# A change to a kernel

A Trainium2 kernel in raw Bass. Each change is traced through the code before it is run; then its result is given, and at the end why.

## The inputs

The reference program's inputs, by name, type and shape:

~~~text
x: float32 [32, 128, 512]
ctx_2048: float32 [32, 128, 512]
mask_BxS2_bk0: bool [32, 128]
L0_attn_wq: float32 [512, 512]
L0_attn_wk: float32 [512, 512]
L0_attn_wv: float32 [512, 512]
L0_attn_wout: float32 [512, 512]
L0_attn_lambda_q1: float32 [64]
L0_attn_lambda_q2: float32 [64]
L0_attn_lambda_k1: float32 [64]
L0_attn_lambda_k2: float32 [64]
L0_attn_subln_weight: float32 [128]
L0_ffn_gate_weight: float32 [128, 512]
L0_ffn_gate_up_proj: float32 [48, 384, 512]
L0_ffn_down_proj: float32 [48, 512, 192]
L0_ffn_old_to_new: int32 [128]
~~~

## The kernel

This version passes the check below. Parts that the changes do not touch are left out, as marked.

~~~python
import math
from contextlib import ExitStack
import numpy as np
import concourse.bass as bass
from concourse import mybir
FP32 = mybir.dt.float32
FP32R = mybir.dt.float32r
BF16 = mybir.dt.bfloat16
I32 = mybir.dt.int32
U8 = mybir.dt.uint8
ALU = mybir.AluOpType
ACT = mybir.ActivationFunctionType
AX = mybir.AxisListType
P = 128
NB = 32
DM = 512
KC = DM // P
NH2 = 8
HALF = 64
NF = HALF // 2
H = NH2 // 2
M = 128
NEXP = 128
E = 48
INTER = 192
CAP = 192
HS = CAP // 2
T = NB * P
EPS = 1e-5
INV_SCALING = float(P) ** 0.5
XSCALE = float(DM) ** -0.5
LAMBDA_INIT = 0.8 - 0.6 * math.exp(-0.3 * 12)
BIG = 1e30
TOKEN = DM + E
ROW = TOKEN + 1
SLOTS = CAP * E
SPARE = 2 * P
class Batch:
    def __init__(self, pair, off, limit):
        self.pair, self.off, self.limit = pair, off, limit
        self.parity = off % 2
        self.half = pair + off // 2
        self.index = 2 * pair + off
    def exists(self):
        return not isinstance(self.pair, int) or 0 <= self.index < self.limit
    def first(self):
        return isinstance(self.pair, int) and self.index == 0
    def is_(self, n):
        return isinstance(self.pair, int) and self.index == n
    def back(self, n):
        return Batch(self.pair, self.off - n, self.limit)
    def next(self):
        return Batch(self.pair, self.off + 1, self.limit)
class Steps:
    def __init__(self, sem, names):
        self.sem, self.names = sem, names.split()
    def after(self, b, name):
        return len(self.names) * b.index + self.names.index(name) + 1
def moved(b, per_batch):
    return b.half * (16 * per_batch) + 16 * per_batch
def decoder_layer(nc, x, ctx_rows, ctx_t, mask, weights, lambdas, subln, gate, gate_up, down_proj,
                  old_to_new, cos_sin, out):
    records = nc.dram_tensor("slot_records", (SLOTS, ROW), FP32, kind="Internal").ap()
    stack = ExitStack()
    with stack:
        def sb(name, shape, dt=FP32):
            return stack.enter_context(nc.sbuf_tensor(name, shape, dt))
        def sem(name):
            return stack.enter_context(nc.semaphore(name))
        w_raw = sb("w_raw", [P, 2, KC, DM])
        w_high = sb("w_high", [P, 4, KC, DM], FP32R)
        w_low = sb("w_low", [P, 4, KC, DM], FP32R)
        W_Q, W_K, W_V, W_OUT = range(4)
# ... lines 74 to 110 left out
        v_sb = sb("v_sb", [P, 2, DM])
        neg_max = sb("neg_max", [P, 2, H])
        neg_max_s = sb("neg_max_s", [P, 2, H])
        probs = sb("probs", [P, 2, H, P])
# ... lines 115 to 150 left out
        row = sb("row", [P, 2, ROW])
        xn3_t = sb("xn3_t", [P, KC, P])
        logits = sb("logits", [P, E])
        top8 = sb("top8", [P, 8])
# ... lines 155 to 157 left out
        lexp = sb("lexp", [P, E])
        lexp_chosen = sb("lexp_chosen", [P, E])
        wsum = sb("wsum", [P, 1])
        winv = sb("winv", [P, 1])
        taken = sb("taken", [P, E])
        pos = sb("pos", [P, E])
        fits = sb("fits", [P, E])
        address = sb("address", [P, E])
        key = sb("key", [P, E])
        slot8 = sb("slot8", [P, 8])
        slot_idx = sb("slot_idx", [P, 2, 8], I32)
        gu_sb = sb("gu_sb", [P, 2, KC, 2 * INTER])
        dn_both = sb("dn_both", [P, 2, 2 * DM])
        dn_sb, dn2_sb = dn_both[:, :, 0:DM], dn_both[0:INTER - P, :, DM:2 * DM]
        assert 2 * (INTER - P) == P
        blank = dn_both[:, :, :].rearrange("p e n -> p (e n)")[:, 0:2 * ROW].rearrange("p (q n) -> p q n", q=2)
        slot_table = sb("slot_table", [P, E * 2], I32)
        scatter_idx = sb("scatter_idx", [P, 2, 2], I32)
        rows = w_raw[:, :, :, :].rearrange("p a c n -> p (a c n)")[:, 0:4 * ROW]\
            .rearrange("p (e h n) -> p e h n", e=2, h=2)
        weight_of = [sb("weight_even", [P, 2]), sb("weight_odd", [P, 2])]
        PART = (P, CAP - P)
        def part(h):
            return slice(h * P, h * P + PART[h])
        def split_buffers(w):
            flat = w[:, :, :, :].rearrange("p m c n -> p (m c n)")
            at = 0
            for parts, *shape in ((P, 2, KC, 2 * INTER), (P, 2, KC, CAP), (P, 2, 1, DM), (P, 2, 1, DM),
                                  (P, 2, 1, CAP), (P, 2, 1, CAP)):
                size = int(np.prod(shape))
                yield flat[0:parts, at:at + size].rearrange("p (e c n) -> p e c n", e=2, c=shape[1])
                at += size
        gu_high, rows_high, dn_high, dn2_both, h1_high, h2_twice = split_buffers(w_high)
        gu_low, rows_low, dn_low, _, h1_low, h2_rest = split_buffers(w_low)
        dn2_high, dn2_low = dn2_both[0:INTER - P], dn2_both[INTER - P:P]
        h2_high, h2_again, h2_low = h2_twice[0:INTER - P], h2_twice[INTER - P:P], h2_rest[0:INTER - P]
        silu1 = sb("silu1", [P, CAP])
        silu2 = sb("silu2", [INTER - P, CAP])
        h1 = sb("h1", [P, CAP])
        h2 = sb("h2", [INTER - P, CAP])
        y = qk_both[:, :].rearrange("p (e h n) -> p e h n", e=2, h=2)
        ps = stack.enter_context(nc.psum_tensor("ps", [P, 8, DM], FP32))
        bank_ta, bank_tb = ps[:, 0, :], ps[:, 1, :]
        banks_qk = ps[:, 2:4, :]
        bank_r = ps[:, 4, :]
        xscore_ps, logit_ps = bank_r[:, 0:M], bank_r[:, M:M + E]
        count_ps = bank_r[:, 2 * M:2 * M + 2 * E]
        bank_o = ps[:, 5, :]
        banks_s = ps[:, 6:8, :]
        bank_v = ps[:, 6, :]
        def blocks(bank):
            return bank.rearrange("p (c n) -> p c n", n=P)
        s_blank = sem("constants_filled")
        s_made = sem("constants_made")
        d_w = [sem(f"weights_loaded{m}") for m in range(4)]
        s_rope = sem("rope_table_loaded")
        s_split_a = sem("weights_high_made")
        s_split_v = sem("weights_low_made")
        s_late = sem("late_weights_loaded")
        once = Batch(0, 0, 1)
        setup_v = Steps(sem("setup_by_vector"), "prod sum old new gap lambda gate absent")
        setup_t = Steps(sem("setup_by_tensor"), "gate")
        setup_a = Steps(sem("setup_by_scalar"), "exp")
# ... lines 221 to 238 left out
        att_t = Steps(sem("attend_tensor"), "scores diffT pv")
        hds_t = Steps(sem("heads_tensor"), "headsT")
        hds_a = Steps(sem("heads_scalar"), "headsT high")
        att_o = Steps(sem("attend_tensor_project"), "proj")
        att_a = Steps(sem("attend_scalar"), "exp diffT square")
        att_v = Steps(sem("attend_vector"), "max negmax inv coef weighted diff sqmean heads")
        att_l = Steps(sem("attend_vector_low"), "low")
        att_p = Steps(sem("attend_pool"), "rstd")
        crs_v = Steps(sem("cross_vector"), "x1 stats aggr eps normed kept score max shifted")
        crs_b = Steps(sem("cross_vector_bias"), "bias")
        crs_p = Steps(sem("cross_pool"), "rstd")
        crs_t = Steps(sem("cross_tensor"), "xT scores probsT readout")
        crs_a = Steps(sem("cross_scalar"), "xT exp probsT")
        out_v = Steps(sem("readout_vector"), "inv coef x2 stats aggr eps normed")
        out_p = Steps(sem("readout_pool"), "rstd")
        rte_t = Steps(sem("route_tensor"), "xT logits counts")
        rte_a = Steps(sem("route_scalar"), "xT exp")
        rte_v = Steps(sem("route_vector"), "logits top8 rest chosen negmax pos taken")
        slt_v = Steps(sem("slots_vector"), "wsum winv fits weights addr key slot8 slots token")
        d_gu = [sem("gate_up_loaded0"), sem("gate_up_loaded1")]
        d_dn = [sem("down_loaded0"), sem("down_loaded1")]
        d_rows = [sem("rows_loaded0"), sem("rows_loaded1")]
        d_add = [sem("outputs_added0"), sem("outputs_added1")]
        gup_t = Steps(sem("gate_up_tensor"), "first second")
        gup_a = Steps(sem("gate_up_scalar"), "silu1 silu2 high1 high2 again")
        gup_v = Steps(sem("gate_up_vector"), "h1 h2 low1 low2")
        wgu_a = Steps(sem("gate_up_weights_scalar"), "high")
        wgu_v = Steps(sem("gate_up_weights_vector"), "low")
        wdn_a = Steps(sem("down_weights_scalar"), "high high2")
        wdn_v = Steps(sem("down_weights_vector"), "low low2")
        ffn_t = Steps(sem("rows_tensor"), "rowsT0 rowsT1")
        ffn_a = Steps(sem("rows_scalar"), "high0 high1")
        ffn_v = Steps(sem("rows_vector"), "low0 low1")
        ffn_w = Steps(sem("rows_vector_kept"), "tokens weight")
        dwn_t = Steps(sem("down_tensor"), "y0 y1")
        dwn_i = Steps(sem("down_vector_index"), "index")
        dwn_v = Steps(sem("down_vector"), "y1")
        dwn_a = Steps(sem("down_scalar"), "y0")
        def raw(m):
            if m == 2:
                return gu_sb[:, :, :, :].rearrange("p e c n -> p (e c n)")[:, 0:KC * DM]\
                    .rearrange("p (c n) -> p c n", c=KC)
            return w_raw[:, m % 3, :, :]
        block = stack.enter_context(nc.Block())
        SKEW = {"norm": 0, "project": 1, "attend": 2, "cross": 3, "route": 4, "slots": 5}
        PAIRS, FIRST, LAST = (NB + 6) // 2, 4, NB // 2 - 1
        def turns(eng, turn, after_first=None):
            def trip(pair):
                for j in range(2):
                    turn({k: Batch(pair, j - s, NB) for k, s in SKEW.items()})
                    if after_first and isinstance(pair, int) and 2 * pair + j == 0:
                        after_first()
            for pair in range(FIRST):
                trip(pair)
            with eng.Fori(FIRST, LAST) as pair:
                trip(pair)
            for pair in range(LAST, PAIRS):
                trip(pair)
        ESKEW = {"gather": 0, "turn": 1, "up": 2, "down": 3}
        EPAIRS, EFIRST, ELAST = (E + 4) // 2, 3, E // 2
        def expert_turns(eng, turn):
            def trip(pair):
                for j in range(2):
                    turn({k: Batch(pair, j - s, E) for k, s in ESKEW.items()})
            for pair in range(EFIRST):
                trip(pair)
            with eng.Fori(EFIRST, ELAST) as pair:
                trip(pair)
            for pair in range(ELAST, EPAIRS):
                trip(pair)
        LOW_PIECES, HIGH_PIECES = 4, 2
        s_paced = {nc.vector.engine: sem("vector_paced"), nc.gpsimd.engine: sem("pool_paced"),
                   nc.scalar.engine: sem("scalar_paced")}
        def settled(eng):
            eng.sem_inc(s_paced[eng.engine], 1)
        @block.sync
        def _(sp):
            def load_first():
                for m in range(3):
                    sp.dma_start(raw(m), weights[m * P:(m + 1) * P, :, :]).then_inc(d_w[m], 16)
                    if m == 0:
                        sp.dma_start(rope_tab[:, :, :], cos_sin).then_inc(s_rope, 16)
                load_x(Batch(0, 1, NB))
            def load_late():
                for n in range(4):
                    sp.dma_start(lam_in[:, n, :], lambdas[n].partition_broadcast(P)).then_inc(s_late, 16)
                sp.dma_start(subln_sb[:, :], subln.rearrange("(p o) -> p o", o=1)).then_inc(s_late, 16)
                sp.dma_start(o2n_i[:, :], old_to_new.rearrange("(p o) -> p o", o=1)).then_inc(s_late, 16)
                sp.dma_start(gate_sb[:, :], gate).then_inc(s_late, 16)
                sp.dma_start(mask_sb[:, :], mask.partition_broadcast(P)).then_inc(s_late, 16)
                sp.wait_ge(s_split_v, 1)
                sp.dma_start(raw(3), weights[3 * P:4 * P, :, :]).then_inc(d_w[3], 16)
            def load_gate_up(e):
                if e.back(2).exists():
                    sp.wait_ge(wgu_v.sem, wgu_v.after(e.back(2), "low"))
                sp.dma_start(gu_sb[:, e.parity, :, :], gate_up[bass.ds(e.index * P, P), :, :])\
                  .then_inc(d_gu[e.parity], 16)
            def load_down(e):
                if e.back(2).exists():
                    sp.wait_ge(wdn_v.sem, wdn_v.after(e.back(2), "low2"))
                sp.dma_start(dn_sb[:, e.parity, :], down_proj[bass.ds(e.index * INTER, P), :])\
                  .then_inc(d_dn[e.parity], 16)
                sp.dma_start(dn2_sb[:, e.parity, :], down_proj[bass.ds(e.index * INTER + P, INTER - P), :])\
                  .then_inc(d_dn[e.parity], 16)
            def load_rows(e):
                if e.back(2).exists():
                    sp.wait_ge(ffn_t.sem, ffn_t.after(e.back(2), "rowsT1"))
                    sp.wait_ge(ffn_w.sem, ffn_w.after(e.back(2), "weight"))
                sp.dma_start(rows[:, e.parity, 0, :], records[bass.ds(e.index * CAP, P), :])\
                  .then_inc(d_rows[e.parity], 16)
                sp.dma_start(rows[0:PART[1], e.parity, 1, :], records[bass.ds(e.index * CAP + P, PART[1]), :])\
                  .then_inc(d_rows[e.parity], 16)
            def load_experts():
                sp.wait_ge(s_split_v, 3)
                sp.wait_ge(s_spare, 16)
                sp.wait_ge(s_empty, 16 * LOW_PIECES)
                sp.wait_ge(s_empty_high, 16 * HIGH_PIECES)
                for off in range(2):
                    load_gate_up(Batch(0, off, E))
                    load_down(Batch(0, off, E))
            by_rank = records.rearrange("(e r) n -> r e n", r=CAP)
            def fill_low(g):
                n = E // LOW_PIECES
                sp.wait_ge(s_blank_rec, 1)
                sp.dma_start(by_rank[0:P, g * n:(g + 1) * n, :], blank[:, 0:1, :].to_broadcast([P, n, ROW]))\
                  .then_inc(s_empty, 16)
            def fill_high(g):
                n = E // HIGH_PIECES
                source = blank[g * (CAP - P):(g + 1) * (CAP - P), 1:2, :]
                sp.dma_start(by_rank[P:CAP, g * n:(g + 1) * n, :],
                             source.to_broadcast([CAP - P, n, ROW])).then_inc(s_empty_high, 16)
            def load_x(n):
                if n.back(2).exists():
                    sp.wait_ge(ln1_a.sem, ln1_a.after(n.back(2), "normed"))
                sp.dma_start(x_ln[:, n.parity, :], x[bass.ds(n.index * P, P), :])\
                  .then_inc(d_xln[n.parity], 16)
# ... lines 375 to 425 left out
        def _(pool):
# ... lines 427 to 448 left out
            def turn(b):
                n, p, a, c, o, s = (b[k] for k in ("norm", "project", "attend", "cross", "route", "slots"))
                def scatter(*ks):
                    for k in ks:
                        pool.indirect_dma_start(
                            out=records,
                            out_offset=bass.IndirectOffsetOnAxis(ap=slot_idx[:, s.parity, k:k + 1], axis=0),
                            in_=row[:, s.parity, :], in_offset=None,
                            bounds_check=SLOTS - 1, oob_is_err=False)\
                            .then_inc(d_last[k] if s.is_(NB - 1) else d_slot[s.parity], 16)
                def scale(steps, ready, b_, rstd, mv):
                    if b_.exists():
                        pool.wait_ge(ready.sem, ready.after(b_, "eps"))
                        pool.tensor_tensor(rstd[:, :], mv[:, 1:2], neg_half[:, 0:1], ALU.pow).then_inc(steps.sem, 1)
                def scatter_ready():
                    pool.wait_ge(slt_v.sem, slt_v.after(s, "token"))
                    settled(pool)
# ... lines 466 to 497 left out
                if p.exists():
# ... lines 499 to 501 left out
                    pool.tensor_tensor(qk_rot[:, 0:NH2, 1, :], qk_cos[:, 0:NH2, 1, :], qk_sin[:, 0:NH2, 0, :],
                                       ALU.add).then_inc(rope_p.sem, 1)
                if early:
                    scatter(4, 5)
# ... lines 506 to 516 left out
            def expert_turn(b):
                d = b["down"]
                if d.exists():
# ... lines 520 to 525 left out
                    for h in range(2):
                        pool.indirect_dma_start(
# ... lines 528 to 530 left out
                            bounds_check=T + SPARE - 1, oob_is_err=True,
                            compute_op=ALU.add).then_inc(d_add[d.parity], 16)
            for par in range(2):
                pool.wait_ge(d_x2[par], 16 * NB // 2)
            expert_turns(pool, expert_turn)
        @block.scalar
        def _(act):
            def copy(dst, src, steps, scale=None):
                if scale is None:
                    act.activation(dst, src, ACT.Copy).then_inc(steps.sem, 1)
                else:
                    act.activation(dst, src, ACT.Copy, scale=scale).then_inc(steps.sem, 1)
            def split(m):
                act.wait_ge(d_w[m], 16)
                act.activation(w_high[:, m, :, :], raw(m), ACT.Copy).then_inc(s_split_a, 1)
            def turn(b):
                n, p, a, c, r = (b[k] for k in ("norm", "project", "attend", "cross", "route"))
# ... lines 548 to 565 left out
                if a.exists():
# ... lines 567 to 569 left out
                    for s in range(2):
                        for h in range(H):
                            last = act.activation(probs[:, s, h, :], blocks(banks_s[:, s, :])[:, h, :], ACT.Exp,
                                                  bias=neg_max_s[:, s, h:h + 1], scale=INV_SCALING,
                                                  accum_out=prob_sum[:, s, h:h + 1])
                    last.then_inc(att_a.sem, 1)
                if r.exists():
                    act.wait_ge(rte_t.sem, rte_t.after(r, "xT"))
# ... lines 578 to 596 left out
                if a.exists():
# ... lines 598 to 600 left out
                    for h in range(H):
                        last = act.activation(squares[:, h, :], blocks(bank_o)[:, h, :], ACT.Square,
                                              accum_out=sq_sum[:, h:h + 1])
                    last.then_inc(att_a.sem, 1)
                if c.exists():
                    act.wait_ge(crs_t.sem, crs_t.after(c, "probsT"))
                    copy(xprobs_t[:, :], bank_ta[:, 0:P], crs_a)
                if p.exists():
                    act.wait_ge(prj_t.sem, prj_t.after(p, "v"))
                    if p.back(2).exists():
                        act.wait_ge(att_t.sem, att_t.after(p.back(2), "pv"))
                    copy(v_sb[:, p.parity, :], bank_v, prj_a)
                if p.exists():
                    act.wait_ge(prj_t.sem, prj_t.after(p, "qT"))
                    if p.back(1).exists():
                        act.wait_ge(att_t.sem, att_t.after(p.back(1), "scores"))
                    copy(q_t[:, :, :], blocks(bank_tb), prj_a)
                    act.wait_ge(prj_t.sem, prj_t.after(p, "kT"))
                    copy(k_t[:, :, :], blocks(bank_ta), prj_a)
                if r.exists():
                    act.wait_ge(rte_v.sem, rte_v.after(r, "negmax"))
                    if r.back(1).exists():
                        act.wait_ge(slt_v.sem, slt_v.after(r.back(1), "wsum"))
                    act.activation(lexp[:, :], logits[:, :], ACT.Exp, bias=lneg_max[:, :])\
                        .then_inc(rte_a.sem, 1)
                if p.first():
                    act.wait_ge(s_late, 16 * 8)
                    act.wait_ge(setup_v.sem, setup_v.after(once, "sum"))
                    act.activation(lam_exp[:, :], lam_sum[:, :], ACT.Exp).then_inc(setup_a.sem, 1)
                if a.first():
                    split(3)
            split(0)
            turns(act, turn)
            def expert_turn(b):
                t, u, d = b["turn"], b["up"], b["down"]
                if t.exists():
                    act.wait_ge(d_gu[t.parity], moved(t, 1))
                    if t.back(2).exists():
                        act.wait_ge(gup_t.sem, gup_t.after(t.back(2), "second"))
                    copy(gu_high[:, t.parity, :, :], gu_sb[:, t.parity, :, :], wgu_a)
                if u.exists():
                    act.wait_ge(gup_t.sem, gup_t.after(u, "first"))
                    if u.back(1).exists():
                        act.wait_ge(gup_v.sem, gup_v.after(u.back(1), "h2"))
                    act.activation(silu1[:, :], ps[:, 2, 0:CAP], ACT.Silu).then_inc(gup_a.sem, 1)
                    act.wait_ge(gup_t.sem, gup_t.after(u, "second"))
                    act.activation(silu2[:, :], ps[0:INTER - P, 3, 0:CAP], ACT.Silu).then_inc(gup_a.sem, 1)
                if t.exists():
                    for h in range(2):
                        act.wait_ge(ffn_t.sem, ffn_t.after(t, f"rowsT{h}"))
                        if t.back(2).exists():
                            act.wait_ge(gup_t.sem, gup_t.after(t.back(2), "second"))
                        copy(rows_high[:, t.parity, :, part(h)],
                             ps[:, h, 0:KC * PART[h]].rearrange("p (c n) -> p c n", c=KC), ffn_a)
                if u.exists():
                    if u.back(2).exists():
                        act.wait_ge(dwn_t.sem, dwn_t.after(u.back(2), "y1"))
                    for h, dst, name in ((h1, h1_high, "h1"), (h2, h2_high, "h2")):
                        act.wait_ge(gup_v.sem, gup_v.after(u, name))
                        copy(dst[:, u.parity, 0, :], h[:, :], gup_a)
                    copy(h2_again[:, u.parity, 0, :], h2[:, :], gup_a)
                if d.exists():
                    act.wait_ge(dwn_t.sem, dwn_t.after(d, "y0"))
                    act.wait_ge(ffn_w.sem, ffn_w.after(d, "weight"))
                    if d.back(2).exists():
                        act.wait_ge(d_add[d.back(2).parity], moved(d.back(2), 2))
                    copy(y[:, d.parity, 0, :], ps[:, 4, :], dwn_a, scale=weight_of[d.parity][:, 0:1])
                if u.exists():
                    act.wait_ge(d_dn[u.parity], moved(u, 2))
                    if u.back(2).exists():
                        act.wait_ge(dwn_t.sem, dwn_t.after(u.back(2), "y1"))
                    copy(dn_high[:, u.parity, 0, :], dn_sb[:, u.parity, :], wdn_a)
                    copy(dn2_high[:, u.parity, 0, :], dn2_sb[:, u.parity, :], wdn_a)
            expert_turns(act, expert_turn)
        @block.vector
        def _(dve):
            def split(m):
                dve.wait_ge(s_split_a, m + 1)
                dve.tensor_tensor(w_low[:, m, :, :], raw(m), w_high[:, m, :, :].bitcast(FP32), ALU.subtract)\
                    .then_inc(s_split_v, 1)
            def setup_attention():
                dve.wait_ge(s_late, 16 * 8)
                dve.tensor_tensor(lam_prod[:, :, :], lam_in[:, 0:2, :], lam_in[:, 2:4, :], ALU.mult)\
                    .then_inc(setup_v.sem, 1)
                dve.wait_ge(setup_v.sem, setup_v.after(once, "prod"))
# ... lines 686 to 697 left out
            def setup_router():
                dve.memset(taken[:, :], 0.0)
                dve.wait_ge(setup_t.sem, setup_t.after(once, "gate"))
                dve.tensor_copy(gate_new[:, :, :], ps[:, 7, 0:KC * E]
                                .rearrange("p (c e) -> p c e", c=KC)).then_inc(setup_v.sem, 1)
                dve.tensor_scalar(absent_bias[:, :], ps[:, 7, KC * E:(KC + 1) * E], -1.0, BIG,
                                  ALU.add, ALU.mult).then_inc(setup_v.sem, 1)
                dve.wait_ge(setup_v.sem, setup_v.after(once, "absent"))
            def turn(b):
                n, p, a, c, r, s = (b[k] for k in ("norm", "project", "attend", "cross", "route", "slots"))
                def sum_of_chosen():
                    dve.wait_ge(rte_a.sem, rte_a.after(s, "exp"))
                    dve.scalar_tensor_tensor(lexp_chosen[:, :], lexp[:, :], 1.0, chosen[:, :],
                                             ALU.mult, ALU.mult, accum_out=wsum[:, :]).then_inc(slt_v.sem, 1)
                def fit():
                    dve.wait_ge(slt_v.sem, slt_v.after(s, "wsum"))
                    dve.reciprocal(winv[:, :], wsum[:, :]).then_inc(slt_v.sem, 1)
                    dve.scalar_tensor_tensor(fits[:, :], pos[:, :], float(CAP), chosen[:, :],
                                             ALU.is_lt, ALU.mult).then_inc(slt_v.sem, 1)
                def weigh():
                    dve.wait_ge(slt_v.sem, slt_v.after(s, "winv"))
                    dve.tensor_scalar(row[:, s.parity, DM:TOKEN], lexp_chosen[:, :], winv[:, :], None,
                                      ALU.mult).then_inc(slt_v.sem, 1)
                    dve.tensor_tensor(address[:, :], slot_base[:, :], pos[:, :], ALU.subtract).then_inc(slt_v.sem, 1)
                def make_key():
                    dve.wait_ge(slt_v.sem, slt_v.after(s, "addr"))
                    dve.tensor_tensor(key[:, :], address[:, :], fits[:, :], ALU.mult).then_inc(slt_v.sem, 1)
                def take_top():
                    dve.wait_ge(slt_v.sem, slt_v.after(s, "key"))
                    settled(dve)
                    dve.max(slot8[:, :], key[:, :]).then_inc(slt_v.sem, 1)
                def make_index():
                    dve.wait_ge(slt_v.sem, slt_v.after(s, "slot8"))
                    if s.back(2).exists():
                        dve.wait_ge(d_slot[s.back(2).parity], moved(s.back(2), 8))
                    dve.tensor_scalar(slot_idx[:, s.parity, :], slot8[:, :], -1.0, float(SLOTS),
                                      ALU.mult, ALU.add).then_inc(slt_v.sem, 1)
                def give_token():
                    dve.tensor_scalar_add(row[:, s.parity, TOKEN:ROW].bitcast(I32),
                                          token_ids[:, bass.ds(s.index, 1)], 0.0).then_inc(slt_v.sem, 1)
# ... lines 738 to 751 left out
                if r.exists():
                    dve.wait_ge(out_v.sem, out_v.after(r, "inv"))
                    dve.tensor_scalar(xcoef[:, :], xneg_max[:, :], BIG, xinv[:, :],
                                      ALU.is_lt, ALU.mult).then_inc(out_v.sem, 1)
                if s.exists() and not s_first:
                    fit()
                if r.exists():
# ... lines 759 to 762 left out
                    dve.scalar_tensor_tensor(x2[:, r.parity, :], bank_r, xcoef[:, :], x1[:, r.parity, :],
                                             ALU.mult, ALU.add).then_inc(out_v.sem, 1)
                if s.exists() and not s_first:
                    weigh()
# ... lines 767 to 806 left out
                if r.exists():
# ... lines 808 to 810 left out
                    dve.tensor_scalar(row[:, r.parity, 0:DM], x2[:, r.parity, :], mv3[:, 0:1], rstd3[:, :],
                                      ALU.subtract, ALU.mult).then_inc(out_v.sem, 1)
                if n.exists():
                    dve.wait_ge(d_xln[n.parity], moved(n, 1))
# ... lines 815 to 839 left out
                if n.exists():
                    dve.wait_ge(ln1_p.sem, ln1_p.after(n, "rstd"))
                    dve.scalar_tensor_tensor(shift1[:, :], mv1[:, 0:1], -1.0, rstd1[:, :],
                                             ALU.mult, ALU.mult).then_inc(ln1.sem, 1)
                if c.exists():
                    dve.wait_ge(crs_v.sem, crs_v.after(c, "stats"))
# ... lines 846 to 856 left out
                if c.exists():
                    if c.back(1).exists():
                        dve.wait_ge(crs_v.sem, crs_v.after(c.back(1), "score"))
                    dve.tensor_scalar(mask_bias[:, :], mask_row, -1.0, BIG, ALU.add, ALU.mult).then_inc(crs_b.sem, 1)
                    dve.wait_ge(crs_p.sem, crs_p.after(c, "rstd"))
                    if c.back(1).exists():
                        dve.wait_ge(crs_t.sem, crs_t.after(c.back(1), "xT"))
                    dve.tensor_scalar(xn2[:, :], x1[:, c.parity, :], mv2[:, 0:1], rstd2[:, :],
                                      ALU.subtract, ALU.mult).then_inc(crs_v.sem, 1)
                if a.exists():
                    dve.wait_ge(att_v.sem, att_v.after(a, "weighted"))
                    if a.back(1).exists():
                        dve.wait_ge(att_t.sem, att_t.after(a.back(1), "diffT"))
                    for h in range(H):
                        last = dve.scalar_tensor_tensor(diff[:, h, :], probs[:, 0, h, :], coef[:, 0, h:h + 1],
                                                        weighted[:, h, :], ALU.mult, ALU.add)
                    last.then_inc(att_v.sem, 1)
                def rotary(buf, i):
                    qk = banks_qk.rearrange("p a (g f) -> p (a g) f", f=NF)
                    dve.tensor_tensor(
                        buf[:, :, :, :].rearrange("p g r f -> p (g r) f"), qk,
                        rope_tab[:, i:i + 1, :].to_broadcast([P, 4 * NH2, NF]), ALU.mult).then_inc(rope.sem, 1)
                if p.first():
                    dve.wait_ge(s_rope, 16)
# ... lines 881 to 886 left out
                if r.exists():
# ... lines 888 to 890 left out
                    if r.back(1).exists():
                        dve.wait_ge(rte_a.sem, rte_a.after(r.back(1), "exp"))
                    dve.tensor_tensor(logits[:, :], logit_ps, absent_bias[:, :], ALU.add).then_inc(rte_v.sem, 1)
                if c.exists():
                    dve.wait_ge(crs_t.sem, crs_t.after(c, "scores"))
                    dve.tensor_tensor(xscore_kept[:, :], xscore_ps, mask_row, ALU.mult).then_inc(crs_v.sem, 1)
                if r.exists():
                    dve.wait_ge(rte_v.sem, rte_v.after(r, "logits"))
# ... lines 899 to 931 left out
                if r.exists():
                    dve.wait_ge(rte_t.sem, rte_t.after(r, "counts"))
                    dve.tensor_tensor(pos[:, :], count_ps[:, 0:E], taken[:, :], ALU.add).then_inc(rte_v.sem, 1)
                    dve.wait_ge(rte_v.sem, rte_v.after(r, "pos"))
                    dve.tensor_tensor(taken[:, :], count_ps[:, E:2 * E], taken[:, :], ALU.add).then_inc(rte_v.sem, 1)
                if a.exists():
                    dve.wait_ge(att_a.sem, att_a.after(a, "square"))
                    dve.tensor_scalar(sq_mean[:, :], sq_sum[:, :], 1.0 / P, EPS, ALU.mult, ALU.add)\
                        .then_inc(att_v.sem, 1)
                if a.exists():
# ... lines 942 to 944 left out
                    dve.tensor_tensor(heads[:, :, :], blocks(bank_o),
                                      rstd_h[:, :].unsqueeze(2).to_broadcast([P, H, P]), ALU.mult)\
                                          .then_inc(att_v.sem, 1)
                if p.first():
                    setup_attention()
                if a.first():
                    split(3)
                if c.first():
                    setup_router()
            turns(dve, turn, lambda: split(0))
            def left_by(dst, src, high):
                return dve.tensor_tensor(dst, src, high.bitcast(FP32), ALU.subtract)
            def expert_turn(b):
                t, u, d = b["turn"], b["up"], b["down"]
                if t.exists():
                    dve.wait_ge(wgu_a.sem, wgu_a.after(t, "high"))
                    if t.back(2).exists():
                        dve.wait_ge(gup_t.sem, gup_t.after(t.back(2), "second"))
                    left_by(gu_low[:, t.parity, :, :], gu_sb[:, t.parity, :, :],
                            gu_high[:, t.parity, :, :]).then_inc(wgu_v.sem, 1)
                if d.exists():
                    dve.wait_ge(ffn_w.sem, ffn_w.after(d, "tokens"))
                    if d.back(2).exists():
                        dve.wait_ge(d_add[d.back(2).parity], moved(d.back(2), 2))
                    dve.tensor_scalar_add(scatter_idx[:, d.parity, :],
                                          slot_table[:, bass.ds(2 * d.index, 2)], 0.0).then_inc(dwn_i.sem, 1)
                if u.exists():
                    dve.wait_ge(gup_a.sem, gup_a.after(u, "silu1"))
                    if u.back(1).exists():
                        dve.wait_ge(gup_v.sem, gup_v.after(u.back(1), "low2"))
                        dve.wait_ge(gup_a.sem, gup_a.after(u.back(1), "again"))
                    dve.tensor_tensor(h1[:, :], silu1[:, :], ps[:, 2, CAP:2 * CAP], ALU.mult).then_inc(gup_v.sem, 1)
                    dve.wait_ge(gup_a.sem, gup_a.after(u, "silu2"))
                    dve.tensor_tensor(h2[:, :], silu2[:, :], ps[INTER - P:P, 3, 0:CAP], ALU.mult)\
                        .then_inc(gup_v.sem, 1)
                if t.exists():
                    for h in range(2):
                        dve.wait_ge(ffn_a.sem, ffn_a.after(t, f"high{h}"))
                        if t.back(2).exists():
                            dve.wait_ge(gup_t.sem, gup_t.after(t.back(2), "second"))
                        left_by(rows_low[:, t.parity, :, part(h)],
                                ps[:, h, 0:KC * PART[h]].rearrange("p (c n) -> p c n", c=KC),
                                rows_high[:, t.parity, :, part(h)]).then_inc(ffn_v.sem, 1)
                if u.exists():
                    if u.back(2).exists():
                        dve.wait_ge(dwn_t.sem, dwn_t.after(u.back(2), "y1"))
                    dve.wait_ge(gup_a.sem, gup_a.after(u, "high1"))
                    left_by(h1_low[:, u.parity, 0, :], h1[:, :], h1_high[:, u.parity, 0, :]).then_inc(gup_v.sem, 1)
                    dve.wait_ge(gup_a.sem, gup_a.after(u, "high2"))
                    if u.first():
                        dve.memset(h2_rest[INTER - P:P].bitcast(FP32), 0.0)
                    left_by(h2_low[:, u.parity, 0, :], h2[:, :], h2_high[:, u.parity, 0, :]).then_inc(gup_v.sem, 1)
                if d.exists():
                    dve.wait_ge(dwn_t.sem, dwn_t.after(d, "y1"))
                    dve.wait_ge(ffn_w.sem, ffn_w.after(d, "weight"))
                    dve.tensor_scalar(y[0:PART[1], d.parity, 1, :], ps[0:PART[1], 5, :],
                                      weight_of[d.parity][0:PART[1], 1:2], None, ALU.mult).then_inc(dwn_v.sem, 1)
                if u.exists():
                    dve.wait_ge(wdn_a.sem, wdn_a.after(u, "high"))
                    left_by(dn_low[:, u.parity, 0, :], dn_sb[:, u.parity, :], dn_high[:, u.parity, 0, :])\
                        .then_inc(wdn_v.sem, 1)
                    dve.wait_ge(wdn_a.sem, wdn_a.after(u, "high2"))
                    left_by(dn2_low[:, u.parity, 0, :], dn2_sb[:, u.parity, :],
                            dn2_high[:, u.parity, 0, :]).then_inc(wdn_v.sem, 1)
# ... lines 1009 to 1022 left out
        def _(pe):
            def gate_columns():
                pe.wait_ge(setup_v.sem, setup_v.after(once, "new"))
                for c in range(KC):
                    pe.matmul(ps[:, 7, c * E:(c + 1) * E], gate_sb[:, c * P:(c + 1) * P], is_new[:, :],
                              start=True, stop=True)
                pe.matmul(ps[:, 7, KC * E:(KC + 1) * E], ones[:, :], is_new[:, :],
                          start=True, stop=True).then_inc(setup_t.sem, 1)
            def transpose4(bank, src):
                for c in range(KC):
                    last = pe.transpose(blocks(bank)[:, c, :], src(c), ident[:, :])
                return last
            def product(dst, left, right, n=KC):
                for c in range(n):
                    last = pe.matmul(dst, left(c), right(c), start=(c == 0), stop=(c == n - 1))
                return last
            def product_r(dst, high, low, m, first):
                if first:
                    pe.wait_ge(s_split_v, m + 1)
                parts = [(high, w_high), (high, w_low), (low, w_high)]
                for n, (left, right) in enumerate(parts):
                    for c in range(KC):
                        last = pe.matmul(dst, left[:, c, :], right[:, m, c, :], start=(n == 0 and c == 0),
                                         stop=(n == 2 and c == KC - 1))
                    yield last
            def turn(b):
# ... lines 1049 to 1056 left out
                if a.exists():
# ... lines 1058 to 1061 left out
                    for h in range(H):
                        for s in range(2):
                            half = slice(s * HALF, (s + 1) * HALF)
                            last = pe.matmul(blocks(banks_s[:, s, :])[:, h, :], q_t[half, h, :], k_t[half, h, :],
                                             start=True, stop=True)
                    last.then_inc(att_t.sem, 1)
                if c.exists():
                    pe.wait_ge(att_v.sem, att_v.after(c, "heads"))
# ... lines 1070 to 1094 left out
                if p.exists():
                    *_, last = product_r(banks_qk[:, 1, :], xn1_high, xn1_low, W_K, p.first())
                    last.then_inc(prj_t.sem, 1)
                if r.exists():
                    pe.wait_ge(rte_a.sem, rte_a.after(r, "xT"))
# ... lines 1100 to 1123 left out
                if a.exists():
# ... lines 1125 to 1127 left out
                    for h in range(H):
                        last = pe.matmul(blocks(bank_o)[:, h, :], diff_t[:, h, :],
                                         v_sb[:, a.parity, h * P:(h + 1) * P], start=True, stop=True)
                    last.then_inc(att_t.sem, 1)
                if p.exists():
                    next(v).then_inc(prj_t.sem, 1)
# ... lines 1134 to 1147 left out
                        pe.wait_ge(att_a.sem, att_a.after(a, "diffT"))
                    rot = qk_rot[:, :, :, :].rearrange("p g r f -> p (g r f)")
                    transpose4(bank_tb, lambda k: rot[:, k * P:(k + 1) * P]).then_inc(prj_t.sem, 1)
                    pe.wait_ge(rope.sem, rope.after(p, "imag_k"))
                    if c.exists():
                        pe.wait_ge(crs_a.sem, crs_a.after(c, "probsT"))
                    transpose4(bank_ta, lambda k: rot[:, DM + k * P:DM + (k + 1) * P]).then_inc(prj_t.sem, 1)
                if c.exists():
                    pe.wait_ge(crs_a.sem, crs_a.after(c, "probsT"))
                    if r.exists():
                        pe.wait_ge(rte_v.sem, rte_v.after(r, "taken"))
                    pe.matmul(bank_r, xprobs_t[:, :], ctx_sb[:, c.parity, :], start=True, stop=True)\
                        .then_inc(crs_t.sem, 1)
                if c.first():
                    if a.exists():
                        pe.wait_ge(att_a.sem, att_a.after(a, "exp"))
                    gate_columns()
            turns(pe, turn)
            def expert_turn(b):
                t, u, d = b["turn"], b["up"], b["down"]
                if u.exists():
                    pe.wait_ge(wgu_v.sem, wgu_v.after(u, "low"))
                    pe.wait_ge(ffn_v.sem, ffn_v.after(u, "low1"))
                    if u.back(1).exists():
                        pe.wait_ge(gup_v.sem, gup_v.after(u.back(1), "h2"))
                    def gate_up_block(dst, m):
                        cols = slice(m * P, (m + 1) * P)
                        pairs = [(gu_high, rows_high), (gu_high, rows_low), (gu_low, rows_high)]
                        for n, (left, right) in enumerate(pairs):
                            for k in range(KC):
                                last = pe.matmul(dst, left[:, u.parity, k, cols], right[:, u.parity, k, :],
                                                 start=(n == 0 and k == 0), stop=(n == 2 and k == KC - 1))
                        return last
                    for m in range(2):
                        last = gate_up_block(ps[:, 2, m * CAP:(m + 1) * CAP], m)
                    last.then_inc(gup_t.sem, 1)
                    gate_up_block(ps[:, 3, 0:CAP], 2).then_inc(gup_t.sem, 1)
                if t.exists():
                    pe.wait_ge(d_rows[t.parity], moved(t, 2))
                    if t.back(1).exists():
                        pe.wait_ge(ffn_v.sem, ffn_v.after(t.back(1), "low1"))
                    for h in range(2):
                        for c in range(KC):
                            n = PART[h]
                            last = pe.transpose(ps[:, h, c * n:(c + 1) * n], rows[0:n, t.parity, h, c * P:(c + 1) * P],
                                                ident[0:n, 0:n])
                        last.then_inc(ffn_t.sem, 1)
                if d.exists():
                    pe.wait_ge(wdn_v.sem, wdn_v.after(d, "low2"))
                    pe.wait_ge(gup_v.sem, gup_v.after(d, "low2"))
                    pe.wait_ge(gup_a.sem, gup_a.after(d, "again"))
                    for h in range(2):
                        if h == 0:
                            if d.back(1).exists():
                                pe.wait_ge(dwn_a.sem, dwn_a.after(d.back(1), "y0"))
                        else:
                            if d.back(1).exists():
                                pe.wait_ge(dwn_v.sem, dwn_v.after(d.back(1), "y1"))
                        dst = ps[0:PART[h], 4 + h, :]
                        pairs = [(h1_high, dn_high, P), (h1_high, dn_low, P), (h1_low, dn_high, P),
                                 (h2_twice, dn2_both, P), (h2_rest, dn2_both, P)]
                        for i, (left, right, n) in enumerate(pairs):
                            last = pe.matmul(dst, left[0:n, d.parity, 0, part(h)], right[0:n, d.parity, 0, :],
                                             start=(i == 0), stop=(i == len(pairs) - 1))
                        last.then_inc(dwn_t.sem, 1)
            expert_turns(pe, expert_turn)
def kernel(x, ctx_2048, mask_BxS2_bk0, L0_attn_wq, L0_attn_wk, L0_attn_wv, L0_attn_wout, L0_attn_lambda_q1,
# ... lines 1215 to 1219 left out
    def chunked(w):
        return w.T.reshape(w.shape[1] // P, P, w.shape[0]).transpose(1, 0, 2)
    def halves(w):
        return w.reshape(NH2, NF, 2, DM).transpose(0, 2, 1, 3).reshape(DM, DM)
# ... lines 1224 to 1250 left out
    ap = {k: nc.dram_tensor(f"in_{k}", v.shape, mybir.dt.from_np(v.dtype), kind="ExternalInput").ap()
          for k, v in arrays.items()}
    out = nc.dram_tensor("layer_out", (T + SPARE, DM), FP32, kind="ExternalOutput").ap()
# ... lines 1254 to 1258 left out
~~~

## The check

Each version is built for the chip and then run in the instruction-level simulator with its race detector on. The run must end, and the outputs must be finite and agree with the reference within bounds. A version can fail by a data race, a semaphore race, a deadlock, NaN or inf, wrong values, a read of memory that it has not written, or a refusal by the build. The simulator fills memory that was never written with NaN and refuses most reads of bytes that still belong to an earlier tile.

## Change 1, to the kernel above

~~~diff
--- before.py
+++ after.py
@@ -179,20 +179,25 @@
         PART = (P, CAP - P)
         def part(h):
             return slice(h * P, h * P + PART[h])
-        def split_buffers(w):
+        def split_buffers(w, *shapes):
             flat = w[:, :, :, :].rearrange("p m c n -> p (m c n)")
             at = 0
-            for parts, *shape in ((P, 2, KC, 2 * INTER), (P, 2, KC, CAP), (P, 2, 1, DM), (P, 2, 1, DM),
-                                  (P, 2, 1, CAP), (P, 2, 1, CAP)):
+            for shape in shapes:
                 size = int(np.prod(shape))
-                yield flat[0:parts, at:at + size].rearrange("p (e c n) -> p e c n", e=2, c=shape[1])
+                yield flat[:, at:at + size].rearrange("p (e c n) -> p e c n", e=2, c=shape[1])
                 at += size
-        gu_high, rows_high, dn_high, dn2_both, h1_high, h2_twice = split_buffers(w_high)
-        gu_low, rows_low, dn_low, _, h1_low, h2_rest = split_buffers(w_low)
+        gu_high, rows_both, dn_high, dn2_both = split_buffers(
+            w_high, (2, KC, 2 * INTER), (2, KC, 2 * CAP), (2, 1, DM), (2, 1, DM))
+        gu_low, dn_low, h1_high, h2_twice, h1_low, h2_rest = split_buffers(
+            w_low, (2, KC, 2 * INTER), (2, 1, DM), (2, 1, CAP), (2, 1, CAP), (2, 1, CAP), (2, 1, CAP))
+        rows_high, rows_low = rows_both[:, :, :, 0:CAP], rows_both[:, :, :, CAP:2 * CAP]
         dn2_high, dn2_low = dn2_both[0:INTER - P], dn2_both[INTER - P:P]
         h2_high, h2_again, h2_low = h2_twice[0:INTER - P], h2_twice[INTER - P:P], h2_rest[0:INTER - P]
         silu1 = sb("silu1", [P, CAP])
         silu2 = sb("silu2", [INTER - P, CAP])
+        gu_part = v_sb[:, :, :].rearrange("p e n -> p (e n)")[:, 0:3 * CAP].rearrange("p (m n) -> p m n", m=3)
+        gu_sum = probs[:, :, :, :].rearrange("p s h n -> p (s h n)")[:, 0:4 * CAP]\
+            .rearrange("p (m n) -> p m n", m=4)
         h1 = sb("h1", [P, CAP])
         h2 = sb("h2", [INTER - P, CAP])
         y = qk_both[:, :].rearrange("p (e h n) -> p e h n", e=2, h=2)
@@ -260,8 +265,8 @@
         d_rows = [sem("rows_loaded0"), sem("rows_loaded1")]
         d_add = [sem("outputs_added0"), sem("outputs_added1")]
         gup_t = Steps(sem("gate_up_tensor"), "first second")
-        gup_a = Steps(sem("gate_up_scalar"), "silu1 silu2 high1 high2 again")
-        gup_v = Steps(sem("gate_up_vector"), "h1 h2 low1 low2")
+        gup_a = Steps(sem("gate_up_scalar"), "part1 part2 silu1 silu2 high1 high2 again")
+        gup_v = Steps(sem("gate_up_vector"), "sum1 sum2 h1 h2 low1 low2")
         wgu_a = Steps(sem("gate_up_weights_scalar"), "high")
         wgu_v = Steps(sem("gate_up_weights_vector"), "low")
         wdn_a = Steps(sem("down_weights_scalar"), "high high2")
@@ -641,10 +646,14 @@
                 if u.exists():
                     act.wait_ge(gup_t.sem, gup_t.after(u, "first"))
                     if u.back(1).exists():
-                        act.wait_ge(gup_v.sem, gup_v.after(u.back(1), "h2"))
-                    act.activation(silu1[:, :], ps[:, 2, 0:CAP], ACT.Silu).then_inc(gup_a.sem, 1)
+                        act.wait_ge(gup_v.sem, gup_v.after(u.back(1), "sum2"))
+                    copy(gu_part[:, 0:2, :], ps[:, 2:4, CAP:2 * CAP], gup_a)
                     act.wait_ge(gup_t.sem, gup_t.after(u, "second"))
-                    act.activation(silu2[:, :], ps[0:INTER - P, 3, 0:CAP], ACT.Silu).then_inc(gup_a.sem, 1)
+                    copy(gu_part[:, 2, :], ps[:, 6, CAP:2 * CAP], gup_a)
+                    act.wait_ge(gup_v.sem, gup_v.after(u, "sum1"))
+                    act.activation(silu1[:, :], gu_sum[:, 0, :], ACT.Silu).then_inc(gup_a.sem, 1)
+                    act.wait_ge(gup_v.sem, gup_v.after(u, "sum2"))
+                    act.activation(silu2[:, :], gu_sum[0:INTER - P, 2, :], ACT.Silu).then_inc(gup_a.sem, 1)
                 if t.exists():
                     for h in range(2):
                         act.wait_ge(ffn_t.sem, ffn_t.after(t, f"rowsT{h}"))
@@ -969,13 +978,24 @@
                     dve.tensor_scalar_add(scatter_idx[:, d.parity, :],
                                           slot_table[:, bass.ds(2 * d.index, 2)], 0.0).then_inc(dwn_i.sem, 1)
                 if u.exists():
+                    dve.wait_ge(gup_a.sem, gup_a.after(u, "part1"))
+                    if u.back(1).exists():
+                        dve.wait_ge(gup_v.sem, gup_v.after(u.back(1), "h2"))
+                        dve.wait_ge(gup_a.sem, gup_a.after(u.back(1), "silu2"))
+                    dve.tensor_tensor(gu_sum[:, 0:2, :], ps[:, 2:4, 0:CAP], gu_part[:, 0:2, :], ALU.add)\
+                        .then_inc(gup_v.sem, 1)
+                    dve.wait_ge(gup_a.sem, gup_a.after(u, "part2"))
+                    dve.tensor_tensor(gu_sum[0:INTER - P, 2, :], ps[0:INTER - P, 6, 0:CAP], gu_part[0:INTER - P, 2, :],
+                                      ALU.add)
+                    dve.tensor_tensor(gu_sum[0:INTER - P, 3, :], ps[INTER - P:P, 6, 0:CAP], gu_part[INTER - P:P, 2, :],
+                                      ALU.add).then_inc(gup_v.sem, 1)
                     dve.wait_ge(gup_a.sem, gup_a.after(u, "silu1"))
                     if u.back(1).exists():
                         dve.wait_ge(gup_v.sem, gup_v.after(u.back(1), "low2"))
                         dve.wait_ge(gup_a.sem, gup_a.after(u.back(1), "again"))
-                    dve.tensor_tensor(h1[:, :], silu1[:, :], ps[:, 2, CAP:2 * CAP], ALU.mult).then_inc(gup_v.sem, 1)
+                    dve.tensor_tensor(h1[:, :], silu1[:, :], gu_sum[:, 1, :], ALU.mult).then_inc(gup_v.sem, 1)
                     dve.wait_ge(gup_a.sem, gup_a.after(u, "silu2"))
-                    dve.tensor_tensor(h2[:, :], silu2[:, :], ps[INTER - P:P, 3, 0:CAP], ALU.mult)\
+                    dve.tensor_tensor(h2[:, :], silu2[:, :], gu_sum[0:INTER - P, 3, :], ALU.mult)\
                         .then_inc(gup_v.sem, 1)
                 if t.exists():
                     for h in range(2):
@@ -1169,19 +1189,20 @@
                     pe.wait_ge(wgu_v.sem, wgu_v.after(u, "low"))
                     pe.wait_ge(ffn_v.sem, ffn_v.after(u, "low1"))
                     if u.back(1).exists():
-                        pe.wait_ge(gup_v.sem, gup_v.after(u.back(1), "h2"))
-                    def gate_up_block(dst, m):
+                        pe.wait_ge(gup_v.sem, gup_v.after(u.back(1), "sum2"))
+                    def gate_up_block(bank, m):
                         cols = slice(m * P, (m + 1) * P)
-                        pairs = [(gu_high, rows_high), (gu_high, rows_low), (gu_low, rows_high)]
-                        for n, (left, right) in enumerate(pairs):
-                            for k in range(KC):
-                                last = pe.matmul(dst, left[:, u.parity, k, cols], right[:, u.parity, k, :],
-                                                 start=(n == 0 and k == 0), stop=(n == 2 and k == KC - 1))
+                        for k in range(KC):
+                            pe.matmul(bank[:, 0:2 * CAP], gu_high[:, u.parity, k, cols], rows_both[:, u.parity, k, :],
+                                      start=(k == 0), stop=False)
+                        for k in range(KC):
+                            last = pe.matmul(bank[:, CAP:2 * CAP], gu_low[:, u.parity, k, cols],
+                                             rows_high[:, u.parity, k, :], start=False, stop=(k == KC - 1))
                         return last
                     for m in range(2):
-                        last = gate_up_block(ps[:, 2, m * CAP:(m + 1) * CAP], m)
+                        last = gate_up_block(ps[:, 2 + m, :], m)
                     last.then_inc(gup_t.sem, 1)
-                    gate_up_block(ps[:, 3, 0:CAP], 2).then_inc(gup_t.sem, 1)
+                    gate_up_block(ps[:, 6, :], 2).then_inc(gup_t.sem, 1)
                 if t.exists():
                     pe.wait_ge(d_rows[t.parity], moved(t, 2))
                     if t.back(1).exists():
~~~

### Trace

1. The hunks in order.
- `split_buffers` now takes shapes. `w_high` holds gu_high, rows_both, dn_high, dn2_both; `w_low` holds gu_low, dn_low, h1_high, h2_twice, h1_low, h2_rest. rows_high and rows_low become halves of rows_both.
- `gu_part` aliases v_sb and `gu_sum` aliases probs.
- gup_a grows to 7 steps and gup_v to 6.
- Scalar: two partial copies, from banks 2:4 and bank 6, then the Silus from gu_sum.
- Vector: three adds into gu_sum; h1 and h2 then read gu_sum.
- Tensor: 384-column matmuls into banks 2, 3 and 6; the wait on the previous expert becomes "sum2".

2. Sizes. A partition of w_high holds 4·4·512 = 8192 elements. The high list takes 2·4·384 = 3072, 2·4·384 = 3072, 1024 and 1024, which is 8192 exactly. The low list takes 3072 + 1024 + 4·384 = 5632. The yields number 4 and 6, as do the names unpacked. `c=shape[1]` is KC or 1, as before, since the old starred shape also began at 2. gu_part needs 3·192 = 576 of v_sb's 1024; gu_sum needs 4·192 = 768 of probs' 1024. No new SBUF is taken. Everything fits.

3. Arithmetic of the tensor block. For k=0..3, `pe.matmul(bank[:, 0:2 * CAP], ...)` puts high·high in columns 0:192 and high·low in 192:384. The output is 384 fp32, within the 512 of a bank. The low·high product then adds into 192:384 with `start=False`. Does the start flag clear something needed? By the Trainium skill's PSUM page, first_mm clears bits over the whole 2 KiB bank; here only k=0 has it, and m=0, 1, 2 use banks 2, 3, 6 alone, so no second group is open in any of them. The written bits of 192:384 are set by the first matmul, so low·high accumulates. No matmul that writes columns 0:192 has `stop=True`; the same page says last_mm has no observable effect on hardware and that hardware allows a synchronised read of a partial sum. The sum is the former three products.

4. Mapping. Formerly Silu read m=0 and h1 multiplied by m=1; m=2 gave gate rows 0:64 and up rows 64:128. Now gu_sum 0 and 1 are m=0 and m=1, slice 2 is m=2 partitions 0:64, and slice 3 is m=2 partitions 64:128 moved to 0:64. `copy(gu_part[:, 2, :], ps[:, 6, CAP:2 * CAP], gup_a)` fills all 128 partitions, so both halves are written before they are read. The values match.

5. Operand legality. Each add has one PSUM input and one SBUF input, inside the one-PSUM-input rule. The slice 3 add reads both inputs from partition 64 and writes to 0. h2 now reads silu2 and gu_sum, both SBUF at partition 0, so the two-quadrant hang condition is absent. The PSUM copies read fp32 through dim 0 partitions with later steps along the row; rows_high is a strided view with row step 384. Matmul operands are all still FP32R, because h1_high and its neighbours moved from one FP32R tensor to another.

6. Step counts. Scalar issue order for u is part1, part2, silu1, silu2, then after the rows copies high1, high2, again: the order of gup_a's names. Vector issues sum1, sum2 (only the second of the pair increments), h1, h2, low1, low2: the order of gup_v's names. For expert 0, part1 = 1 and again = 7; sum1 = 1 and low2 = 6. For expert 1, part1 = 8 and sum2 = 8. For expert 47, again = 336 and low2 = 288. Each semaphore has one incrementing engine.

7. Deadlock, expert 0. PE waits for low and low1 from the prior turn, fills banks 2 and 3, increments first, fills bank 6, increments second. Scalar does part1, then part2 after second, then waits for sum1. Vector waits for part1, does sum1, waits for part2, does the two adds, waits for silu1. Scalar does silu1, waits for sum2, does silu2. Vector then does h1 and h2. Expert 1 adds waits only on expert 0's sum2, h2 and silu2, all issued earlier. No cycle; a middle trip repeats with parities alternating, and trip 47 has the same order with no later u.

8. Write-after-read for the removed h2 waits. silu1 of expert 1 overwrites what h1 of expert 0 reads, and scalar now waits only for sum2 of expert 0 at its first copy. Is it exposed? Before silu1, scalar waits for `gup_v.after(u, "sum1")`, and vector issues sum1 of expert 1 only after `dve.wait_ge(gup_v.sem, gup_v.after(u.back(1), "h2"))`. That line orders it, for silu2 too. gu_part is rewritten after sum2 of the previous expert, its last reader. gu_sum is rewritten after h2 and silu2 of the previous expert, which cover all four readers.

9. PSUM banks. PE rewrites 2, 3 and 6 after sum2 of the previous expert. Vector waited for part1 and part2 before that add, so scalar's reads are covered as well. part1 reads 2:4 while PE writes 6: different banks. part2 reads 6 while sum1 reads 2:4: different banks. sum2 reads 6 after part2; meanwhile scalar is in SBUF for the Silus, and PE is in 0, 1, 4 and 5. No shared bank.

10. Same-engine reads on Vector. The Trainium skill's VectorE page says the drain does not make a read after write safe. h1 reads gu_sum 1, and first waits for silu1, which scalar issued after sum1 completed. h2 reads slice 3 after silu2, issued after sum2. The uncounted first add (slice 2) is read by scalar after the second add's increment; VectorE's queue is strict FIFO by the TensorE page, and the passing code's `last.then_inc(att_v.sem, 1)` loop has the same form under the same detector. Is FIFO completion guaranteed there? The pages give the queue order, and the start of a held instruction kept back until the pipe drains; that leaves only a small doubt.

11. Crossing from attention to experts. v_sb was read by PE's pv matmuls. Scalar first writes gu_part after `gup_t.after(u, "first")`, an increment by a later PE matmul, and the TensorE page says matmuls complete in order. probs was written by scalar and read by vector in the printed lines; vector writes gu_sum after part1, behind all of that. Bank 6's old readers (v copy, exp, score maxima) precede wgu_a and wgu_v on their own queues, and PE waits for `wgu_v.after(u, "low")`. Omitted lines may hold further aliases of v_sb or probs; nothing printed shows one in the expert phase.

12. Moved weight buffers. rows_low now lies in w_high: vector writes it after ffn_a, hence after rowsT, hence after every projection matmul; reuse waits for "second" of t−2, the last reader of rows_both. h1_high, h2_high and h2_again now lie in w_low: written after the gate-up product, and reused after y1 of u−2. dn_low's new offsets overlap nothing. `dve.memset(h2_rest[INTER - P:P].bitcast(FP32), 0.0)` still zeroes partitions 64:128 of both parities, under the new h2_rest, before low2 of expert 0, and PE waits for low2.

13. No fault found. The riskiest access is silu1's overwrite after the h2 wait was dropped, closed by vector's wait for h2 of the previous expert ahead of sum1. What remains open is an unprinted alias of probs or v_sb, and the stop flag on half the columns. The forecast is that the version passes.

Verdict before the run: it passes the check (chance of passing: 87 in 100).

### Result

The version passed the check. It also gave the right result on a Trainium2 chip.

## Why change 1 passed

A near version failed with a data race:

~~~text
RaceCondition: Serialization hazard (Vector (DVE) instruction with SBUF inputs in different quadrants then Vector (DVE) read through the second SBUF read interface): the earlier instruction is DVE instruction #1751 and engine DVE is only synchronized with DVE instructions through #1750 when the current instruction issues; the earlier instruction's two SBUF tensor inputs start in different quadrants (groups of 32 partitions), the current one has two SBUF tensor inputs or may run in a two-port perf mode (trn2: and reads a quadrant of the earlier one's second input), and the engine does not wait until it is empty before any instruction after the earlier one, the current one included: it can han [cut]
~~~

From that version to this one:

~~~diff
--- before.py
+++ after.py
@@ -196,6 +196,7 @@
         silu1 = sb("silu1", [P, CAP])
         silu2 = sb("silu2", [INTER - P, CAP])
-        gu_part = sb("gu_part", [P, 3, CAP])
-        gu_sum = sb("gu_sum", [P, 3, CAP])
+        gu_part = v_sb[:, :, :].rearrange("p e n -> p (e n)")[:, 0:3 * CAP].rearrange("p (m n) -> p m n", m=3)
+        gu_sum = probs[:, :, :, :].rearrange("p s h n -> p (s h n)")[:, 0:4 * CAP]\
+            .rearrange("p (m n) -> p m n", m=4)
         h1 = sb("h1", [P, CAP])
         h2 = sb("h2", [INTER - P, CAP])
@@ -985,6 +986,8 @@
                         .then_inc(gup_v.sem, 1)
                     dve.wait_ge(gup_a.sem, gup_a.after(u, "part2"))
-                    dve.tensor_tensor(gu_sum[:, 2, :], ps[:, 6, 0:CAP], gu_part[:, 2, :], ALU.add)\
-                        .then_inc(gup_v.sem, 1)
+                    dve.tensor_tensor(gu_sum[0:INTER - P, 2, :], ps[0:INTER - P, 6, 0:CAP], gu_part[0:INTER - P, 2, :],
+                                      ALU.add)
+                    dve.tensor_tensor(gu_sum[0:INTER - P, 3, :], ps[INTER - P:P, 6, 0:CAP], gu_part[INTER - P:P, 2, :],
+                                      ALU.add).then_inc(gup_v.sem, 1)
                     dve.wait_ge(gup_a.sem, gup_a.after(u, "silu1"))
                     if u.back(1).exists():
@@ -993,5 +996,5 @@
                     dve.tensor_tensor(h1[:, :], silu1[:, :], gu_sum[:, 1, :], ALU.mult).then_inc(gup_v.sem, 1)
                     dve.wait_ge(gup_a.sem, gup_a.after(u, "silu2"))
-                    dve.tensor_tensor(h2[:, :], silu2[:, :], gu_sum[INTER - P:P, 2, :], ALU.mult)\
+                    dve.tensor_tensor(h2[:, :], silu2[:, :], gu_sum[0:INTER - P, 3, :], ALU.mult)\
                         .then_inc(gup_v.sem, 1)
                 if t.exists():
~~~

The easiest place to break was h2. The up half of m=2 sits in bank 6 on partitions 64:128, while silu2 starts at 0. The passing version keeps h2 right by moving that half while one operand is still in PSUM: `gu_sum[0:INTER - P, 3, :]` is the sum of `ps[INTER - P:P, 6, 0:CAP]` and `gu_part[INTER - P:P, 2, :]`. So h2 reads silu2 and gu_sum both from partition 0.

In the near version h2 multiplied `silu2[:, :]` by `gu_sum[INTER - P:P, 2, :]`: two SBUF inputs, in quadrants 0 and 2. The message states the rule, and the Trainium skill's VectorE page gives the same condition: after such an instruction, a later Vector read through the second interface in a shared quadrant can hang if nothing waits or is held in between. The message names no pair; the earlier instruction is likely h2, the later one likely `left_by(h1_low[:, u.parity, 0, :], h1[:, :], ...)`, whose two full-height SBUF inputs follow a wait on `high1`, which covers h1 but not h2.

The original kernel also crossed quadrants, but its second operand was `ps[INTER - P:P, 3, 0:CAP]`, in PSUM, so only one input was SBUF. That the near version hangs a chip is not run.

The trace in hindsight. Step 5 decided it: each add keeps one PSUM and one SBUF input, and h2's inputs both start at 0, so the two-quadrant condition is absent. Step 7 is false in "Expert 1 adds waits only on expert 0's sum2, h2 and silu2": Vector also waits before h1 for expert 0's `low2` (6) and `again` (7), both issued earlier, so there is still no cycle. Steps 10 and 11 left doubts about the uncounted add and unprinted aliases; the detector found no race and the chip run was right. The half-stopped columns of step 3 also gave right values in both. Step 11 leaned partly on left-out lines for bank 6's older readers.

To carry over. When a Vector operand moves from PSUM to SBUF, check that the instruction's two SBUF inputs now start in the same 32-partition quadrant; shift partitions in an instruction with only one SBUF input.
